# Transformer layer: quantised cross product, causal self-attention, LoRA-merged feed-forward projection

A Trainium2 kernel in raw Bass, and a series of changes to it. Each change is traced through the code, then its result is given.

The kernel works through eight pairs of batch items: each engine runs its own instruction stream, all but sync with a `pair` function, and the streams are joined only by counting semaphores. Sync streams context chunks through `raw` and weights through four `stage` slots, ACT makes quantised codes, fp16 high parts and the softmax exponentials, DVE makes low parts, norms, rotary embedding and the rest of softmax, and the tensor engine runs matmuls and transposes. Pair 0 also finishes converting the weights, while the cross product of pair i + 1 is prepared inside pair i. Buffers are shared: `stage` covers `vv`, `vs`, `pr` and `pt`, and `rope` also holds `q8_tile`, `c_h` and `c_l`. Gpsimd adds the output bias and stores each attention result to DRAM, after which a second phase merges the LoRA weights and applies the feed-forward layer.

## The inputs

The reference program's inputs, by name, type and shape:

~~~text
x: float32 [16, 64, 1024]
ctx_4096: float32 [16, 1024, 1024]
L0_xattn_x1_scale: float32 [1]
L0_xattn_x1_zp: float32 [1]
L0_xattn_x2_scale: float32 [1]
L0_xattn_x2_zp: float32 [1]
L0_attn_qkv_w: float32 [1024, 3072]
L0_attn_qkv_b: float32 [3072]
L0_attn_out_w: float32 [1024, 1024]
L0_attn_out_b: float32 [1024]
L0_ffn_W: float32 [1024, 1024]
L0_ffn_bias: float32 [1024]
L0_ffn_A: float32 [16, 16, 1024]
L0_ffn_Bf: float32 [16, 1024, 16]
L0_ffn_coeffs: float32 [16]
L0_ffn_scales: float32 [16]
~~~

## The kernel

This version passes the check below.

~~~python
from contextlib import ExitStack
import numpy as np
import concourse.bass as bass
from concourse import mybir
P = 128
BATCH, SEQ, DM = 16, 64, 1024
CTX = 1024
HEADS, DH = 32, 32
HALF = DH // 2
PAIRS = BATCH // 2
KC = DM // P
NT = 512
RANK = 256
CHUNKS = 2 * CTX // P
GROUPS = 4
HPG = HEADS // GROUPS
EPS = 1e-5
MASK = -66504.0
QMAX = 255.0
QMID = 128.0
XSC, WSC, CSC = 64.0, 64.0, 16.0
RAW, U8, QR = 2, 4, 4
RSQRT_MAGIC = 0x5F3759DF
W_QKV, W_ALL = 24, 32
STATS_LINKS = 14
F32, F16 = mybir.dt.float32, mybir.dt.float16
I32, U8T = mybir.dt.int32, mybir.dt.uint8
ALU = mybir.AluOpType
ACT = mybir.ActivationFunctionType
AX = mybir.AxisListType
C_ID, C_MASK, C_COS, C_SIN, C_SCAL, C_END = 0, 128, 192, 224, 256, 260
def build(nc, x, ctx_in, consts, scal, qkv_w, out_w, bias_rows, out_bias, ffn_wt, ffn_bias, lora_a, lora_b, lora_w, out):
    x_pair = x.rearrange("(i b) t d -> i (b t) d", b=2)
    out_pair = out.rearrange("(i b) t d -> i (b t) d", b=2)
    ctx_v = ctx_in.rearrange("(i b) (c p) n -> i b c p n", b=2, p=P)
    x2_dram = nc.dram_tensor("x2_scratch", (PAIRS, P, DM), F32, kind="Internal").ap()
    es = ExitStack()
    with es:
        def sb(name, shape, dt):
            return es.enter_context(nc.sbuf_tensor(name, shape, dt))
        def sem(name):
            return es.enter_context(nc.semaphore(name))
        wq_h = sb("wq_h", [P, KC, 3 * DM], F16)
        wq_l = sb("wq_l", [P, KC, 3 * DM], F16)
        wo_h = sb("wo_h", [P, KC, DM], F16)
        wo_l = sb("wo_l", [P, KC, DM], F16)
        xa = sb("xa", [P, DM], F32)
        xb = sb("xb", [P, DM], F32)
        lnt = sb("lnt", [P, DM], F32)
        q1t = sb("q1t", [P, KC, 2, 2, SEQ], F16)
        xn_h = sb("xn_h", [P, KC, P], F16)
        xn_l = sb("xn_l", [P, KC, P], F16)
        raw = sb("raw", [P, RAW, DM], F32)
        code8 = sb("code8", [P, U8, DM], U8T)
        code16 = sb("code16", [P, QR, DM], F16)
        rope = sb("rope", [P, 4, NT], F32)
        at = sb("at", [P, 6 * DM], F32)
        cst = sb("cst", [P, C_END], F32)
        bias_t = sb("bias_t", [P, 2, NT], F16)
        ones_t = sb("ones_t", [P, P], F16)
        outb = sb("outb", [P, DM], F32)
        st = sb("st", [P, 2, 6], F32)
        mv = sb("mv", [P, 2], F32)
        nw = sb("nw", [P, 4], F32)
        rs1 = sb("rs1", [P, 1], F32)
        qc = sb("qc", [P, 4], F32)
        smx = sb("smx", [P, 2, HPG], F32)
        ssum = sb("ssum", [P, 2, HPG], F32)
        lw = sb("lw", [P, 2, 2], F32)
        qkt = at[:, 0:2 * DM].rearrange("p (j c) -> p j c", j=4)
        vv = at[:, 2 * DM:3 * DM]
        vs = at[:, 3 * DM:4 * DM]
        pr = at[:, 4 * DM:5 * DM].rearrange("p (j c) -> p j c", j=2)
        pt = at[:, 5 * DM:6 * DM].rearrange("p (j c) -> p j c", j=2)
        stage = at[:, 2 * DM:6 * DM].rearrange("p (j c) -> p j c", j=4)
        c_hl = rope[:, 0:2, :].bitcast(F16)
        c_h = c_hl[:, 0, :].rearrange("p (m t) -> p m t", m=KC)
        c_l = c_hl[:, 1, :].rearrange("p (m t) -> p m t", m=KC)
        ident = cst[:, C_ID:C_ID + P]
        mask = cst[:, C_MASK:C_MASK + SEQ].unsqueeze(1).to_broadcast([P, HPG, SEQ])
        cosb = cst[:, C_COS:C_COS + DH].unsqueeze(1).to_broadcast([P, NT // DH, DH])
        sin_lo = cst[:, C_SIN:C_SIN + HALF].unsqueeze(1).to_broadcast([P, NT // DH, HALF])
        sin_hi = cst[:, C_SIN + HALF:C_SIN + DH].unsqueeze(1).to_broadcast([P, NT // DH, HALF])
        s1, z1 = cst[:, C_SCAL:C_SCAL + 1], cst[:, C_SCAL + 1:C_SCAL + 2]
        s2, z2 = cst[:, C_SCAL + 2:C_SCAL + 3], cst[:, C_SCAL + 3:C_SCAL + 4]
        w32 = wq_l[:, :, :].rearrange("p k n -> p (k n)").bitcast(F32)
        la = w32[:, 0:2 * DM].rearrange("p (j d) -> p j d", j=2)
        lb = w32[:, 2 * DM:4 * DM].rearrange("p (j d) -> p j d", j=2)
        wt = w32[:, 4 * DM:12 * DM].rearrange("p (k d) -> p k d", k=KC)
        w16 = wq_h[:, :, :].rearrange("p k n -> p (k n)")
        wf_h = w16[:, 0:8 * DM].rearrange("p (k d) -> p k d", k=KC)
        wf_l = w16[:, 8 * DM:16 * DM].rearrange("p (k d) -> p k d", k=KC)
        tail32 = w16[:, 16 * DM:24 * DM].bitcast(F32)
        fbias = tail32[:, 0:DM]
        xs = [tail32[:, DM:2 * DM], tail32[:, 2 * DM:3 * DM]]
        q1v = q1t[:, :, :, :, :].rearrange("p k b h t -> p (k b h t)")
        yn_h = [xn_h[:, :, :], q1v[:, 0:DM].rearrange("p (k t) -> p k t", k=KC)]
        yn_l = [xn_l[:, :, :], q1v[:, DM:2 * DM].rearrange("p (k t) -> p k t", k=KC)]
        yo = [xa[:, :], xb[:, :]]
        D = [es.enter_context(nc.psum_tensor(f"dense{n}", [P, NT], F32)) for n in range(2)]
        T = [es.enter_context(nc.psum_tensor(f"turn{n}", [P, NT], F32)) for n in range(2)]
        S = [es.enter_context(nc.psum_tensor(f"score{n}", [P, NT], F32)) for n in range(2)]
        X = [es.enter_context(nc.psum_tensor(f"cross{n}", [P, NT], F32)) for n in range(2)]
        s_cst = sem("s_cst")
        s_brow = sem("s_brow")
        s_bset = sem("s_bset")
        s_bhi = sem("s_bhi")
        s_blo = sem("s_blo")
        s_x = sem("s_x")
        s_raw = [sem(f"s_raw{n}") for n in range(RAW)]
        s_stg = [sem(f"s_stg{n}") for n in range(4)]
        s_whi = sem("s_whi")
        s_wlo = sem("s_wlo")
        s_dv = sem("s_dv")
        s_qc = sem("s_qc")
        s_a = sem("s_a")
        s_xn = sem("s_xn")
        s_at = sem("s_at")
        s_ah = sem("s_ah")
        s_al = sem("s_al")
        s_xt = sem("s_xt")
        s_xh = sem("s_xh")
        s_xl = sem("s_xl")
        s_u8 = sem("s_u8")
        s_q = sem("s_q")
        s_cmm = sem("s_cmm")
        s_ce = sem("s_ce")
        s_cp = sem("s_cp")
        s_qkv = sem("s_qkv")
        s_rt = sem("s_rt")
        s_qr = sem("s_qr")
        s_qkt = sem("s_qkt")
        s_qke = sem("s_qke")
        s_v = sem("s_v")
        s_vs = sem("s_vs")
        s_sc = sem("s_sc")
        s_mask = sem("s_mask")
        s_sub = sem("s_sub")
        s_exp = sem("s_exp")
        s_p = sem("s_p")
        s_pt = sem("s_pt")
        s_pte = sem("s_pte")
        s_pv = sem("s_pv")
        s_ch = sem("s_ch")
        s_cl = sem("s_cl")
        s_out = sem("s_out")
        s_o = sem("s_o")
        s_st = sem("s_st")
        s_ld2 = sem("s_ld2")
        s_lb = sem("s_lb")
        s_wf = sem("s_wf")
        s_wsum = sem("s_wsum")
        s_wfh = sem("s_wfh")
        s_wfl = sem("s_wfl")
        s_x2 = [sem(f"s_x2{n}") for n in range(2)]
        s_n3 = sem("s_n3")
        s_yt = sem("s_yt")
        s_yh = sem("s_yh")
        s_yl = sem("s_yl")
        s_ffn = sem("s_ffn")
        s_res = sem("s_res")
        s_end = [sem(f"s_end{n}") for n in range(2)]
        block = es.enter_context(nc.Block())
        def wait(eng, semaphore, value):
            if not isinstance(value, int) or value > 0:
                eng.wait_ge(semaphore, value)
        def stage_slot(j):
            if j < W_QKV:
                return j % 4, j // 4
            return 2 + j % 2, W_QKV // 4 + (j - W_QKV) // 2
        def stage_before(j):
            s, n = stage_slot(j)
            earlier = [k for k in range(j) if stage_slot(k)[0] == s]
            return earlier[-1] if earlier else None
        def weight_parts(j):
            kc, col = j % KC, j // KC
            if col < 3:
                return wq_h[:, kc, col * DM:(col + 1) * DM], wq_l[:, kc, col * DM:(col + 1) * DM]
            return wo_h[:, kc, :], wo_l[:, kc, :]
        @block.sync
        def _(sp):
            def load_chunk(i, c):
                wait(sp, s_u8, CHUNKS * i + c + 1 - RAW)
                sp.dma_start(raw[:, c % RAW, :], ctx_v[i, c // KC, c % KC, :, :]).then_inc(s_raw[c % RAW], 16)
            def load_weight(j):
                s, _ = stage_slot(j)
                prev = stage_before(j)
                if prev is not None:
                    wait(sp, s_wlo, prev + 1)
                kc, col = j % KC, j // KC
                src = qkv_w[kc * P:(kc + 1) * P, col * DM:(col + 1) * DM] if col < 3 else out_w[kc * P:(kc + 1) * P, :]
                sp.dma_start(stage[:, s, :], src).then_inc(s_stg[s], 16)
            for c in range(CHUNKS):
                load_chunk(0, c)
                load_weight(c)
            for j in range(16, 20):
                load_weight(j)
            for c in range(3):
                load_chunk(1, c)
            for j in range(20, W_QKV):
                load_weight(j)
            for c, js in ((3, (24, 25)), (4, ()), (5, (26, 27)), (6, ()), (7, (28, 29, 30, 31))):
                load_chunk(1, c)
                for j in js:
                    load_weight(j)
            for c in range(8, CHUNKS):
                load_chunk(1, c)
            with sp.Fori(1, PAIRS - 1) as i:
                for c in range(CHUNKS):
                    load_chunk(i + 1, c)
            wait(sp, s_qkv, 6 * PAIRS)
            sp.dma_start(la, lora_a.rearrange("(j p) d -> p j d", p=P)).then_inc(s_ld2, 16)
            sp.dma_start(lb, lora_b.rearrange("(j p) d -> p j d", p=P)).then_inc(s_ld2, 16)
            sp.dma_start(lw[:, :, :], lora_w.rearrange("(j p) c -> p j c", p=P)).then_inc(s_ld2, 16)
            sp.dma_start(fbias, ffn_bias.rearrange("(a n) -> a n", a=1).to_broadcast([P, DM])).then_inc(s_ld2, 16)
            wt_v = ffn_wt.rearrange("(k p) n -> p k n", p=P)
            for h in range(2):
                sp.dma_start(wt[:, 4 * h:4 * h + 4, :], wt_v[:, 4 * h:4 * h + 4, :]).then_inc(s_ld2, 16)
            def load_x2(t, s):
                wait(sp, s_res, 2 * t - 2)
                sp.dma_start(xs[s], x2_dram[t, :, :]).then_inc(s_x2[s], 16)
            wait(sp, s_st, 16 * PAIRS)
            load_x2(0, 0)
            load_x2(1, 1)
            with sp.Fori(1, PAIRS // 2) as j:
                for s in range(2):
                    load_x2(2 * j + s, s)
        @block.gpsimd
        def _(pool):
            pool.dma_start(xa[:, :], x_pair[0, :, :]).then_inc(s_x, 16)
            wait(pool, s_cst, 48)
            wait(pool, s_blo, 64)
            def pair(i, more):
                wait(pool, s_ce, 4 * (i + 1))
                wait(pool, s_st, 16 * i)
                pool.tensor_tensor(xb[:, :], xa[:, :], outb[:, :], ALU.add).then_inc(s_cp, 1)
                if more:
                    wait(pool, s_cp, i + 1)
                    wait(pool, s_xn, i + 1)
                    pool.dma_start(xa[:, :], x_pair[i + 1, :, :]).then_inc(s_x, 16)
                wait(pool, s_o, 2 * (i + 1))
                pool.dma_start(x2_dram[i, :, :], xb[:, :]).then_inc(s_st, 16)
            pair(0, True)
            with pool.Fori(1, PAIRS - 1) as i:
                pair(i, True)
            pair(PAIRS - 1, False)
            wait(pool, s_st, 16 * PAIRS)
            with pool.Fori(0, PAIRS // 2) as j:
                for s in range(2):
                    wait(pool, s_res, 4 * j + 2 * s + 2)
                    pool.dma_start(out_pair[2 * j + s, :, :], yo[s]).then_inc(s_end[s], 16)
            for s in range(2):
                wait(pool, s_end[s], 16 * (PAIRS // 2))
        @block.scalar
        def _(act):
            act.dma_start(cst[:, 0:C_SCAL], consts).then_inc(s_cst, 16)
            act.dma_start(cst[:, C_SCAL:C_END], scal).then_inc(s_cst, 16)
            act.dma_start(outb[:, :], out_bias.rearrange("(a n) -> a n", a=1).to_broadcast([P, DM])).then_inc(s_cst, 16)
            wait(act, s_bset, 1)
            for j in range(4):
                act.dma_start(lnt[32 * j:32 * j + 2, :], bias_rows[2 * j:2 * j + 2, :]).then_inc(s_brow, 16)
            wait(act, s_brow, 64)
            act.activation(bias_t[:, :, :].rearrange("p a n -> p (a n)"), lnt[:, :], ACT.Copy, scale=WSC).then_inc(s_bhi, 1)
            wait(act, s_bset, 2)
            xb16 = xb[:, :].bitcast(F16)
            for j in range(4):
                act.dma_start(bias_t[32 * j + 1:32 * j + 2, :, :],
                              xb16[32 * j:32 * j + 1, 0:DM].rearrange("p (a n) -> p a n", a=2)).then_inc(s_blo, 16)
            def weight_hi(j):
                s, n = stage_slot(j)
                wait(act, s_stg[s], 16 * (n + 1))
                act.activation(weight_parts(j)[0], stage[:, s, :], ACT.Copy, scale=WSC).then_inc(s_whi, 1)
            def quantise(i, c):
                wait(act, s_raw[c % RAW], 16 * ((CHUNKS // RAW) * i + c // RAW + 1))
                wait(act, s_q, CHUNKS * i + c + 1 - U8)
                act.activation(code8[:, c % U8, :], raw[:, c % RAW, :], ACT.Identity,
                               scale=qc[:, 1:2], bias=z2).then_inc(s_u8, 1)
            def x_high(i, e):
                wait(act, s_xt, 2 * i + e + 1)
                act.activation(xn_h[:, 4 * e:4 * e + 4, :].rearrange("p k t -> p (k t)"), T[e][:, :],
                               ACT.Copy).then_inc(s_xh, 1)
            def a_high(i, e):
                wait(act, s_at, 2 * i + e + 1)
                act.activation(q1t[:, 4 * e:4 * e + 4, :, 0, :],
                               T[e][:, :].rearrange("p (k b t) -> p k b t", k=4, b=2), ACT.Copy).then_inc(s_ah, 1)
            def qk_evac(i, j):
                wait(act, s_qkt, 4 * i + j + 1)
                act.activation(qkt[:, j, :], T[j % 2][:, :], ACT.Copy).then_inc(s_qke, 1)
            def v_evac(i, n):
                wait(act, s_qkv, 6 * i + 5 + n)
                wait(act, s_wlo, W_QKV)
                act.activation(vv[:, n * NT:(n + 1) * NT], D[n][:, :], ACT.Copy, scale=1.0 / (XSC * WSC)).then_inc(s_v, 1)
            def v_swap(i):
                wait(act, s_v, 2 * i + 2)
                act.dma_start(vs[0:SEQ, :], vv[SEQ:P, :]).then_inc(s_vs, 16)
                act.dma_start(vs[SEQ:P, :], vv[0:SEQ, :]).then_inc(s_vs, 16)
            def exponent(i, g):
                wait(act, s_sub, 4 * i + g + 1)
                act.activation(pr[:, g % 2, :], pr[:, g % 2, :], ACT.Exp).then_inc(s_exp, 1)
            def p_evac(i, g):
                wait(act, s_pt, 4 * i + g + 1)
                wait(act, s_pv, 4 * i + g - 1)
                act.activation(pt[:, g % 2, :], T[g % 2][:, :], ACT.Copy).then_inc(s_pte, 1)
            def c_high(i, e):
                wait(act, s_pv, 4 * i + 4)
                act.activation(c_h[:, e::2, :], D[e][:, :].rearrange("p (m t) -> p m t", m=4), ACT.Copy,
                               scale=CSC).then_inc(s_ch, 1)
            def pair(i, ahead, weights):
                for e in range(2):
                    x_high(i, e)
                def q(*cs):
                    if ahead:
                        for c in cs:
                            quantise(i + 1, c)
                def w(*js):
                    if weights:
                        for j in range(*js):
                            weight_hi(j)
                q(0, 1)
                qk_evac(i, 0)
                w(16, 20)
                q(2)
                qk_evac(i, 1)
                w(20, 24)
                q(3)
                w(24, 26)
                if ahead:
                    a_high(i + 1, 0)
                    a_high(i + 1, 1)
                q(4, 5)
                qk_evac(i, 2)
                v_evac(i, 0)
                w(26, 28)
                q(6, 7)
                qk_evac(i, 3)
                w(28, 30)
                v_evac(i, 1)
                v_swap(i)
                w(30, 32)
                exponent(i, 0)
                q(8)
                exponent(i, 1)
                q(9)
                p_evac(i, 0)
                q(10, 11)
                p_evac(i, 1)
                exponent(i, 2)
                exponent(i, 3)
                q(12, 13)
                p_evac(i, 2)
                q(14, 15)
                p_evac(i, 3)
                c_high(i, 0)
                c_high(i, 1)
            wait(act, s_qc, 1)
            a_high(0, 0)
            a_high(0, 1)
            for c in range(CHUNKS):
                quantise(0, c)
                weight_hi(c)
            pair(0, True, True)
            with act.Fori(1, PAIRS - 1) as i:
                pair(i, True, False)
            pair(PAIRS - 1, False, False)
            for u in range(2 * KC):
                wait(act, s_wsum, u + 1)
                act.activation(wf_h[:, u // 2, u % 2 * NT:(u % 2 + 1) * NT], wt[:, u // 2, u % 2 * NT:(u % 2 + 1) * NT],
                               ACT.Copy, scale=WSC).then_inc(s_wfh, 1)
            def y_high(t, s):
                for e in range(2):
                    wait(act, s_yt, 2 * t + e + 1)
                    act.activation(yn_h[s][:, 4 * e:4 * e + 4, :].rearrange("p k t -> p (k t)"), T[e][:, :],
                                   ACT.Copy).then_inc(s_yh, 1)
            with act.Fori(0, PAIRS // 2) as j:
                for s in range(2):
                    y_high(2 * j + s, s)
        @block.vector
        def _(dve):
            links = {"base": 0, "n": 0}
            def link(ins):
                links["n"] += 1
                ins.then_inc(s_dv, 1)
                wait(dve, s_dv, links["base"] + links["n"])
            def mean_rstd(src, scale):
                dve.bn_stats(st[:, 0, :], src[:, 0:NT])
                link(dve.bn_stats(st[:, 1, :], src[:, NT:DM]))
                dve.memset(nw[:, 3:4], 0.0)
                link(dve.bn_aggr(mv[:, :], st[:, :, :].rearrange("p a b -> p (a b)")))
                v, y, t = nw[:, 1:2], nw[:, 0:1], nw[:, 2:3]
                link(dve.tensor_scalar(v, mv[:, 1:2], EPS, None, ALU.add))
                link(dve.tensor_scalar(t.bitcast(I32), v.bitcast(I32), 1, None, ALU.logical_shift_right))
                link(dve.tensor_scalar(y.bitcast(I32), t.bitcast(I32), -1.0, float(RSQRT_MAGIC), ALU.mult, ALU.add))
                for n in range(3):
                    link(dve.scalar_tensor_tensor(t, y, v, y, ALU.mult, ALU.mult))
                    link(dve.tensor_scalar(t, t, -0.5, 1.5, ALU.mult, ALU.add))
                    link(dve.scalar_tensor_tensor(y, y, scale if n == 2 else 1.0, t, ALU.mult, ALU.mult))
            def norm1(i):
                wait(dve, s_x, 16 * (i + 1))
                mean_rstd(xa[:, :], 1.0)
                wait(dve, s_xt, 2 * i)
                link(dve.tensor_scalar(lnt[:, :], xa[:, :], mv[:, 0:1], nw[:, 0:1], ALU.subtract, ALU.mult))
                q8 = q8_tile
                wait(dve, s_qr, 4 * i - 2)
                link(dve.tensor_scalar(q8, lnt[:, :], qc[:, 0:1], z1, ALU.mult, ALU.add))
                dve.tensor_scalar(lnt[:, :], q8, z1, None, ALU.subtract, ALU.add, accum_out=rs1[:, :]).then_inc(s_a, 1)
                wait(dve, s_a, i + 1)
                link(dve.tensor_scalar(rs1[:, :], rs1[:, :], qc[:, 3:4], None, ALU.mult))
                link(dve.tensor_scalar(xa[:, :], xa[:, :], rs1[:, :], None, ALU.add))
            def norm2(i):
                wait(dve, s_ce, 4 * i + 4)
                mean_rstd(xa[:, :], XSC)
                wait(dve, s_at, 2 * i + 2)
                dve.tensor_scalar(lnt[:, :], xa[:, :], mv[:, 0:1], nw[:, 0:1], ALU.subtract, ALU.mult).then_inc(s_xn, 1)
            def x_low(i, e):
                wait(dve, s_xh, 2 * i + e + 1)
                dve.tensor_tensor(xn_l[:, 4 * e:4 * e + 4, :].rearrange("p k t -> p (k t)"), T[e][:, :],
                                  xn_h[:, 4 * e:4 * e + 4, :].rearrange("p k t -> p (k t)"), ALU.subtract).then_inc(s_xl, 1)
            def a_low(i, e):
                wait(dve, s_ah, 2 * i + e + 1)
                dve.tensor_tensor(q1t[:, 4 * e:4 * e + 4, :, 1, :],
                                  T[e][:, :].rearrange("p (k b t) -> p k b t", k=4, b=2),
                                  q1t[:, 4 * e:4 * e + 4, :, 0, :], ALU.subtract).then_inc(s_al, 1)
            def weight_lo(j):
                s, _ = stage_slot(j)
                wait(dve, s_whi, j + 1)
                dve.scalar_tensor_tensor(weight_parts(j)[1], stage[:, s, :], WSC, weight_parts(j)[0],
                                         ALU.mult, ALU.subtract).then_inc(s_wlo, 1)
            def codes(i, c):
                wait(dve, s_u8, CHUNKS * i + c + 1)
                wait(dve, s_cmm, CHUNKS * i + c + 1 - QR)
                dve.tensor_scalar(code16[:, c % QR, :], code8[:, c % U8, :], QMID, None, ALU.subtract).then_inc(s_q, 1)
            def cross_evac(i, b):
                wait(dve, s_cmm, CHUNKS * i + 8 * (b + 1))
                rows = slice(b * SEQ, (b + 1) * SEQ)
                for n in range(2):
                    dst = xa[rows, n * NT:(n + 1) * NT]
                    link(dve.scalar_tensor_tensor(dst, X[n][0:SEQ, :], qc[0:SEQ, 2:3], dst, ALU.mult, ALU.add))
                    dve.scalar_tensor_tensor(dst, X[n][SEQ:P, :], qc[SEQ:P, 2:3], dst, ALU.mult, ALU.add).then_inc(s_ce, 1)
            def rotate(i, j):
                wait(dve, s_qkv, 6 * i + j + 1)
                wait(dve, s_qr, 4 * i + j)
                src = D[j % 2][:, :].rearrange("p (h d) -> p h d", d=DH)
                t1 = rope[:, 0, :].rearrange("p (h d) -> p h d", d=DH)
                t2 = rope[:, 1, :].rearrange("p (h d) -> p h d", d=DH)
                dve.tensor_tensor(t1, src, cosb, ALU.mult)
                dve.tensor_tensor(t2[:, :, 0:HALF], src[:, :, HALF:DH], sin_lo, ALU.mult)
                dve.tensor_tensor(t2[:, :, HALF:DH], src[:, :, 0:HALF], sin_hi, ALU.mult).then_inc(s_rt, 1)
                wait(dve, s_rt, 4 * i + j + 1)
                wait(dve, s_qkt, 4 * i + j - 1)
                dve.tensor_tensor(rope[:, 2 + j % 2, :], rope[:, 0, :], rope[:, 1, :], ALU.add).then_inc(s_qr, 1)
            def softmax_in(i, g):
                p3 = pr[:, g % 2, :].rearrange("p (h k) -> p h k", k=SEQ)
                wait(dve, s_sc, 4 * i + g + 1)
                wait(dve, s_pt, 4 * i + g - 1)
                dve.scalar_tensor_tensor(p3, S[g % 2][:, :].rearrange("p (h k) -> p h k", k=SEQ), DH ** -0.5, mask,
                                         ALU.mult, ALU.add).then_inc(s_mask, 1)
                wait(dve, s_mask, 4 * i + g + 1)
                link(dve.tensor_reduce(smx[:, g % 2, :], p3, AX.X, ALU.max))
                dve.tensor_tensor(p3, p3, smx[:, g % 2, :].unsqueeze(2).to_broadcast([P, HPG, SEQ]),
                                  ALU.subtract).then_inc(s_sub, 1)
            def softmax_out(i, g):
                p3 = pr[:, g % 2, :].rearrange("p (h k) -> p h k", k=SEQ)
                wait(dve, s_exp, 4 * i + g + 1)
                link(dve.tensor_reduce(ssum[:, g % 2, :], p3, AX.X, ALU.add))
                link(dve.reciprocal(ssum[:, g % 2, :], ssum[:, g % 2, :]))
                dve.tensor_tensor(p3, p3, ssum[:, g % 2, :].unsqueeze(2).to_broadcast([P, HPG, SEQ]),
                                  ALU.mult).then_inc(s_p, 1)
            def c_low(i, e):
                wait(dve, s_ch, 2 * i + e + 1)
                dve.scalar_tensor_tensor(c_l[:, e::2, :], D[e][:, :].rearrange("p (m t) -> p m t", m=4), CSC,
                                         c_h[:, e::2, :], ALU.mult, ALU.subtract).then_inc(s_cl, 1)
            def out_evac(i, n):
                wait(dve, s_out, 2 * i + n + 1)
                wait(dve, s_cp, i + 1)
                dst = xb[:, n * NT:(n + 1) * NT]
                dve.scalar_tensor_tensor(dst, D[n][:, :], 1.0 / (CSC * WSC), dst, ALU.mult, ALU.add).then_inc(s_o, 1)
            def pair(i, ahead, weights):
                def q(*cs):
                    if ahead:
                        for c in cs:
                            codes(i + 1, c)
                def w(*js):
                    if weights:
                        for j in range(*js):
                            weight_lo(j)
                x_low(i, 0)
                x_low(i, 1)
                rotate(i, 0)
                w(16, 20)
                rotate(i, 1)
                w(20, 24)
                if ahead:
                    norm1(i + 1)
                rotate(i, 2)
                w(24, 26)
                q(0, 1, 2, 3)
                rotate(i, 3)
                if ahead:
                    a_low(i + 1, 0)
                    a_low(i + 1, 1)
                w(26, 28)
                q(4, 5, 6, 7)
                w(28, 32)
                wait(dve, s_wlo, W_ALL)
                softmax_in(i, 0)
                softmax_in(i, 1)
                softmax_out(i, 0)
                q(8)
                softmax_out(i, 1)
                if ahead:
                    cross_evac(i + 1, 0)
                softmax_in(i, 2)
                q(9)
                softmax_in(i, 3)
                softmax_out(i, 2)
                q(10, 11)
                softmax_out(i, 3)
                q(12, 13, 14, 15)
                c_low(i, 0)
                c_low(i, 1)
                if ahead:
                    cross_evac(i + 1, 1)
                    norm2(i + 1)
                out_evac(i, 0)
                out_evac(i, 1)
            dve.memset(lnt[:, :], 0.0).then_inc(s_bset, 1)
            dve.memset(ones_t[:, :], XSC)
            wait(dve, s_bhi, 1)
            dve.scalar_tensor_tensor(xb[:, :].bitcast(F16)[:, 0:DM], lnt[:, :], WSC,
                                     bias_t[:, :, :].rearrange("p a n -> p (a n)"), ALU.mult, ALU.subtract).then_inc(s_bset, 1)
            wait(dve, s_cst, 48)
            link(dve.reciprocal(qc[:, 0:1], s1))
            link(dve.reciprocal(qc[:, 1:2], s2))
            link(dve.tensor_tensor(qc[:, 2:3], s1, s2, ALU.mult))
            link(dve.tensor_scalar(qc[:, 3:4], z2, -1.0, QMID, ALU.mult, ALU.add))
            dve.tensor_tensor(qc[:, 3:4], qc[:, 3:4], qc[:, 2:3], ALU.mult).then_inc(s_qc, 1)
            wait(dve, s_qc, 1)
            q8_tile = rope[:, 0, :].bitcast(U8T)[:, 0:DM]
            norm1(0)
            a_low(0, 0)
            a_low(0, 1)
            for c in range(CHUNKS):
                codes(0, c)
                weight_lo(c)
                if c == 8:
                    cross_evac(0, 0)
            cross_evac(0, 1)
            norm2(0)
            per_pair = 2 * STATS_LINKS + 4 + 4 + 3 * GROUPS
            start = links["n"]
            def run(i, ahead, weights):
                links["base"], links["n"] = start + per_pair * i, 0
                pair(i, ahead, weights)
                assert not ahead or links["n"] == per_pair, links["n"]
            run(0, True, True)
            with dve.Fori(1, PAIRS - 1) as i:
                run(i, True, False)
            run(PAIRS - 1, False, False)
            wait(dve, s_ld2, 16 * 6)
            link(dve.tensor_tensor(lw[:, :, 0:1], lw[:, :, 0:1], lw[:, :, 1:2], ALU.mult))
            for j in range(2):
                dve.tensor_scalar(lb[:, j, :], lb[:, j, :], lw[:, j, 0:1], None, ALU.mult).then_inc(s_lb, 1)
            def merged_low(u):
                wait(dve, s_wfh, u + 1)
                cols = slice(u % 2 * NT, (u % 2 + 1) * NT)
                dve.scalar_tensor_tensor(wf_l[:, u // 2, cols], wt[:, u // 2, cols], WSC, wf_h[:, u // 2, cols],
                                         ALU.mult, ALU.subtract).then_inc(s_wfl, 1)
            def norm3(t, s, k):
                wait(dve, s_x2[s], 16 * (k + 1))
                mean_rstd(xs[s], XSC)
                wait(dve, s_yt, 2 * t)
                dve.tensor_scalar(lnt[:, :], xs[s], mv[:, 0:1], nw[:, 0:1], ALU.subtract, ALU.mult).then_inc(s_n3, 1)
                link(dve.tensor_tensor(xs[s], xs[s], fbias, ALU.add))
            def y_low(t, s):
                for e in range(2):
                    wait(dve, s_yh, 2 * t + e + 1)
                    dve.tensor_tensor(yn_l[s][:, 4 * e:4 * e + 4, :].rearrange("p k t -> p (k t)"), T[e][:, :],
                                      yn_h[s][:, 4 * e:4 * e + 4, :].rearrange("p k t -> p (k t)"),
                                      ALU.subtract).then_inc(s_yl, 1)
            def y_evac(t, s, k):
                for n in range(2):
                    wait(dve, s_ffn, 2 * t + n + 1)
                    if n == 0:
                        wait(dve, s_end[s], 16 * k)
                    cols = slice(n * NT, (n + 1) * NT)
                    dve.scalar_tensor_tensor(yo[s][:, cols], D[n][:, :], 1.0 / (XSC * WSC), xs[s][:, cols],
                                             ALU.mult, ALU.add).then_inc(s_res, 1)
            for u in range(2 * KC):
                wait(dve, s_wf, u + 1)
                cols = slice(u % 2 * NT, (u % 2 + 1) * NT)
                dve.tensor_tensor(wt[:, u // 2, cols], X[u % 2][:, :], wt[:, u // 2, cols], ALU.add).then_inc(s_wsum, 1)
                if u > 0:
                    merged_low(u - 1)
            merged_low(2 * KC - 1)
            norm3(0, 0, 0)
            y_low(0, 0)
            per_two = 2 * (STATS_LINKS + 1)
            start2 = links["base"] + links["n"]
            def two(j, last):
                links["base"], links["n"] = start2 + per_two * j, 0
                norm3(2 * j + 1, 1, j)
                y_low(2 * j + 1, 1)
                y_evac(2 * j, 0, j)
                if not last:
                    norm3(2 * j + 2, 0, j + 1)
                    y_low(2 * j + 2, 0)
                y_evac(2 * j + 1, 1, j)
                assert last or links["n"] == per_two, links["n"]
            two(0, False)
            with dve.Fori(1, PAIRS // 2 - 1) as j:
                two(j, False)
            two(PAIRS // 2 - 1, True)
        @block.tensor
        def _(pe):
            def turn(bank, src, e, done):
                for k in range(4):
                    c = (4 * e + k) * P
                    ins = pe.transpose(bank[:, k * P:(k + 1) * P], src[:, c:c + P], ident)
                ins.then_inc(done, 1)
            def dense(bank, a_h, a_l, w_h, w_l, col, started, between=()):
                between = list(between)
                for k in range(KC):
                    w_hi, w_lo = w_h[:, k, col:col + NT], w_l[:, k, col:col + NT]
                    pe.matmul(bank[:, :], a_h[:, k, :], w_hi, start=(k == 0 and not started), stop=False)
                    pe.matmul(bank[:, :], a_h[:, k, :], w_lo, start=False, stop=False)
                    ins = pe.matmul(bank[:, :], a_l[:, k, :], w_hi, start=False, stop=(k == KC - 1))
                    if k % 3 == 2 and between:
                        between.pop(0)()
                assert not between
                return ins
            def bias(bank, n):
                j = n % 4
                pe.matmul(bank[:, :], ones_t[32 * j:32 * j + 2, :], bias_t[32 * j:32 * j + 2, n // 4, :],
                          start=True, stop=False)
            def chunk(i, c):
                b, kc = c // KC, c % KC
                if c == 0:
                    wait(pe, s_al, 2 * (i + 1))
                    wait(pe, s_ce, 4 * i)
                if c == KC:
                    wait(pe, s_ce, 4 * i + 2)
                wait(pe, s_q, CHUNKS * i + c + 1)
                lhs = q1t[:, kc, b, :, :].rearrange("p h t -> p (h t)")
                for n in range(2):
                    ins = pe.matmul(X[n][:, :], lhs, code16[:, c % QR, n * NT:(n + 1) * NT],
                                    start=(kc == 0), stop=(kc == KC - 1))
                ins.then_inc(s_cmm, 1)
            def a_turn(i, e):
                wait(pe, s_a, i + 1)
                turn(T[e], lnt, e, s_at)
            def qk_turn(i, j, ahead):
                wait(pe, s_qr, 4 * i + j + 1)
                if j < 2:
                    wait(pe, s_xl, 2 * i + j + 1)
                elif ahead:
                    wait(pe, s_al, 2 * (i + 1) + j - 1)
                else:
                    wait(pe, s_qke, 4 * i + j - 1)
                turn(T[j % 2], rope[:, 2 + j % 2, :], 0, s_qkt)
            def qkv(i, j, between=()):
                n = [0, 2, 1, 3, 4, 5][j]
                if j < 2:
                    wait(pe, s_o, 2 * i - 1 + j)
                else:
                    wait(pe, s_rt, 4 * i + j - 1)
                bias(D[j % 2], n)
                dense(D[j % 2], xn_h, xn_l, wq_h, wq_l, n * NT, True, between).then_inc(s_qkv, 1)
            def scores(i, g):
                wait(pe, s_mask, 4 * i + g - 1)
                if g == 0:
                    wait(pe, s_qke, 4 * i + 4)
                rows = slice(32 * g, 32 * g + 32)
                for m in range(HPG):
                    c = (m % 4) * P
                    for b in range(2):
                        q_ap = qkt[rows, 2 * (m // 4), c + b * SEQ:c + (b + 1) * SEQ]
                        k_ap = qkt[rows, 2 * (m // 4) + 1, c + b * SEQ:c + (b + 1) * SEQ]
                        ins = pe.matmul(S[g % 2][b * SEQ:(b + 1) * SEQ, m * SEQ:(m + 1) * SEQ], q_ap, k_ap,
                                        start=True, stop=True)
                ins.then_inc(s_sc, 1)
            def p_turn(i, g):
                wait(pe, s_p, 4 * i + g + 1)
                if g < 2:
                    wait(pe, s_qke, 4 * i + 3 + g)
                else:
                    wait(pe, s_pte, 4 * i + g - 1)
                turn(T[g % 2], pr[:, g % 2, :], 0, s_pt)
            def values_due(i, g):
                wait(pe, s_pte, 4 * i + g + 1)
                if g == 0:
                    wait(pe, s_v, 2 * i + 2)
                    wait(pe, s_vs, 32 * (i + 1))
            def values(i, g):
                for m in range(HPG):
                    par, h = m % 2, 4 * m + g
                    rows = slice(par * SEQ, (par + 1) * SEQ)
                    for b in range(2):
                        v_ap = (vv if par == b else vs)[rows, h * DH:(h + 1) * DH]
                        c = (m // 2) * P + b * SEQ
                        ins = pe.matmul(D[par][32 * g:32 * g + 32, c:c + SEQ], v_ap, pt[rows, g % 2, c:c + SEQ],
                                        start=True, stop=True)
                ins.then_inc(s_pv, 1)
            def project(i, n):
                if n == 0:
                    wait(pe, s_cl, 2 * i + 2)
                dense(D[n], c_h, c_l, wo_h, wo_l, n * NT, False).then_inc(s_out, 1)
            def pair(i, ahead, weights):
                def c(*cs):
                    if ahead:
                        for n in cs:
                            chunk(i + 1, n)
                def later(*cs):
                    return [lambda n=n: c(n) for n in cs]
                wait(pe, s_xn, i + 1)
                wait(pe, s_al, 2 * (i + 1))
                for e in range(2):
                    wait(pe, s_pte, 4 * i - 1 + e)
                    turn(T[e], lnt, e, s_xt)
                wait(pe, s_xl, 2 * i + 2)
                wait(pe, s_wlo, 8) if weights else None
                qkv(i, 0)
                wait(pe, s_wlo, 16) if weights else None
                qkv(i, 1)
                qk_turn(i, 0, ahead)
                qkv(i, 2)
                qk_turn(i, 1, ahead)
                qkv(i, 3)
                if ahead:
                    for e in range(2):
                        wait(pe, s_qke, 4 * i + 1 + e)
                        a_turn(i + 1, e)
                qk_turn(i, 2, ahead)
                wait(pe, s_wlo, W_QKV) if weights else None
                qkv(i, 4, later(0, 1))
                qk_turn(i, 3, ahead)
                qkv(i, 5, later(2, 3))
                c(4)
                scores(i, 0)
                scores(i, 1)
                c(5, 6)
                p_turn(i, 0)
                scores(i, 2)
                values_due(i, 0)
                c(7)
                values(i, 0)
                p_turn(i, 1)
                c(8)
                scores(i, 3)
                values_due(i, 1)
                c(9)
                values(i, 1)
                p_turn(i, 2)
                c(10)
                values_due(i, 2)
                c(11)
                values(i, 2)
                p_turn(i, 3)
                values_due(i, 3)
                c(12)
                values(i, 3)
                c(13, 14, 15)
                wait(pe, s_wlo, W_ALL) if weights else None
                project(i, 0)
                project(i, 1)
            wait(pe, s_cst, 48)
            for e in range(2):
                a_turn(0, e)
            for n in range(CHUNKS):
                chunk(0, n)
            wait(pe, s_blo, 64)
            pair(0, True, True)
            with pe.Fori(1, PAIRS - 1) as i:
                pair(i, True, False)
            pair(PAIRS - 1, False, False)
            wait(pe, s_lb, 2)
            for u in range(2 * KC):
                if u >= 2:
                    wait(pe, s_wsum, u - 1)
                for j in range(2):
                    ins = pe.matmul(X[u % 2][:, :], la[:, j, u // 2 * P:(u // 2 + 1) * P],
                                    lb[:, j, u % 2 * NT:(u % 2 + 1) * NT], start=(j == 0), stop=(j == 1))
                ins.then_inc(s_wf, 1)
            def y_turn(t, first=False):
                wait(pe, s_n3, t + 1)
                for e in range(2):
                    wait(pe, s_pte, 4 * PAIRS) if first else wait(pe, s_yl, 2 * t - 1 + e)
                    turn(T[e], lnt, e, s_yt)
            def ffn(t, s):
                wait(pe, s_yl, 2 * t + 2)
                for n in range(2):
                    wait(pe, s_res, 2 * t - 1 + n)
                    dense(D[n], yn_h[s], yn_l[s], wf_h, wf_l, n * NT, False).then_inc(s_ffn, 1)
            y_turn(0, first=True)
            wait(pe, s_wfl, 2 * KC)
            wait(pe, s_o, 2 * PAIRS)
            def two(j, last):
                y_turn(2 * j + 1)
                ffn(2 * j, 0)
                if not last:
                    y_turn(2 * j + 2)
                ffn(2 * j + 1, 1)
            two(0, False)
            with pe.Fori(1, PAIRS // 2 - 1) as j:
                two(j, False)
            two(PAIRS // 2 - 1, True)
def _constants():
    t = np.arange(P) % SEQ
    inv = (1.0 / (np.float32(10000.0) ** (np.arange(HALF, dtype=np.float32) / np.float32(HALF)))).astype(np.float32)
    ang = t.astype(np.float32)[:, None] * inv[None, :]
    scale = np.float32(1.0 / (XSC * WSC))
    cos, sin = np.cos(ang).astype(np.float32) * scale, np.sin(ang).astype(np.float32) * scale
    mask = np.where(np.arange(SEQ)[None, :] <= t[:, None], 0.0, MASK).astype(np.float32)
    return np.concatenate([np.eye(P, dtype=np.float32), mask, cos, cos, -sin, sin], axis=1)
def kernel(**inputs):
    import concourse.bacc as bacc
    from concourse.bass_utils import run_bass_kernel_spmd
    a = {k: np.asarray(v) for k, v in inputs.items()}
    f = np.ascontiguousarray
    scal = np.concatenate([a[f"L0_xattn_{n}"].reshape(1, 1) for n in ("x1_scale", "x1_zp", "x2_scale", "x2_zp")], axis=1)
    blocks = np.concatenate([a["L0_attn_qkv_b"], np.zeros(2 * NT, np.float32)]).reshape(2, 4, NT)
    rows = blocks.transpose(1, 0, 2).reshape(4, 1, 2 * NT)
    arrays = {
        "x": f(a["x"]),
        "ctx": f(a["ctx_4096"]),
        "consts": _constants(),
        "scal": f(np.broadcast_to(scal, (P, 4))),
        "qkv_w": f(a["L0_attn_qkv_w"]),
        "out_w": f(a["L0_attn_out_w"]),
        "bias_rows": f(np.broadcast_to(rows, (4, 2, 2 * NT)).reshape(8, 2 * NT)),
        "out_bias": f(a["L0_attn_out_b"]),
        "ffn_wt": f(a["L0_ffn_W"].T),
        "ffn_bias": f(a["L0_ffn_bias"]),
        "lora_a": f(a["L0_ffn_A"].reshape(RANK, DM)),
        "lora_b": f(a["L0_ffn_Bf"].transpose(0, 2, 1).reshape(RANK, DM)),
        "lora_w": f(np.repeat(np.stack([a["L0_ffn_coeffs"], a["L0_ffn_scales"]], axis=1), RANK // 16, axis=0)),
    }
    nc = bacc.Bacc("TRN2", target_bir_lowering=False, num_devices=1)
    args = [nc.dram_tensor(f"in_{k}", v.shape, mybir.dt.from_np(v.dtype), kind="ExternalInput").ap()
            for k, v in arrays.items()]
    result = nc.dram_tensor("result", (BATCH, SEQ, DM), F32, kind="ExternalOutput").ap()
    build(nc, *args, result)
    r = run_bass_kernel_spmd(nc, [{f"in_{k}": v for k, v in arrays.items()}], core_ids=[0])
    return r.results[0]["result"]
~~~

## The check

Each version is built for the chip and then run in the instruction-level simulator with its race detector on. The run must end, and the outputs must be finite and agree with the reference within bounds. A version can fail by a data race (a PSUM bank conflict among them), a semaphore race, a deadlock, NaN or inf, wrong values, a read of memory that it has not written, or a refusal by the build. The simulator fills memory that was never written with NaN and refuses most reads of bytes that still belong to an earlier tile.

## Change 1, to the kernel above

~~~diff
--- before.py
+++ after.py
@@ -199,11 +199,15 @@
                 load_chunk(1, c)
             for j in range(20, W_QKV):
                 load_weight(j)
-            for c, js in ((3, (24, 25)), (4, ()), (5, (26, 27)), (6, ()), (7, (28, 29, 30, 31))):
+            for c in range(3, 8):
                 load_chunk(1, c)
-                for j in js:
-                    load_weight(j)
-            for c in range(8, CHUNKS):
+            for j in range(24, 28):
+                load_weight(j)
+            for c in range(8, 12):
+                load_chunk(1, c)
+            for j in range(28, W_ALL):
+                load_weight(j)
+            for c in range(12, CHUNKS):
                 load_chunk(1, c)
             with sp.Fori(1, PAIRS - 1) as i:
                 for c in range(CHUNKS):
@@ -240,8 +244,7 @@
                     pool.dma_start(xa[:, :], x_pair[i + 1, :, :]).then_inc(s_x, 16)
                 wait(pool, s_o, 2 * (i + 1))
                 pool.dma_start(x2_dram[i, :, :], xb[:, :]).then_inc(s_st, 16)
-            pair(0, True)
-            with pool.Fori(1, PAIRS - 1) as i:
+            with pool.Fori(0, PAIRS - 1) as i:
                 pair(i, True)
             pair(PAIRS - 1, False)
             wait(pool, s_st, 16 * PAIRS)
@@ -606,8 +609,7 @@
                     y_low(2 * j + 2, 0)
                 y_evac(2 * j + 1, 1, j)
                 assert last or links["n"] == per_two, links["n"]
-            two(0, False)
-            with dve.Fori(1, PAIRS // 2 - 1) as j:
+            with dve.Fori(0, PAIRS // 2 - 1) as j:
                 two(j, False)
             two(PAIRS // 2 - 1, True)
         @block.tensor
~~~

The change regroups the sync queue's loads so that `load_chunk(1, c)` for c = 3 to 7 precedes weights 24 to 27, and folds the peeled first iterations on gpsimd and vector into their loops. Two things are to be checked: whether every `s_u8` count awaited by `load_chunk` is reachable before ACT needs a weight queued behind it, and whether the folded loops' waits hold at index zero.

`load_chunk(1, c)` waits for `s_u8` at 16 + c + 1 - 2 = 15 + c, so chunks 3 to 7 ask for 18 to 22. On ACT the prologue's `quantise` calls give 16. In `pair(0, True, True)` the calls `q(0, 1)`, `q(2)` and `q(3)` bring 20, and the next line is `w(24, 26)`. There `weight_hi(24)` has slot 2 and n = 6, and waits for `s_stg[2]` at 112. Weights 2, 6, 10, 14, 18 and 22 supply 96; the seventh load of that slot is `load_weight(24)`.

The sync queue now puts `load_weight(24)` behind `load_chunk(1, 6)`, which waits for `s_u8` at 21. The 21st increment is `quantise(1, 4)` in `q(4, 5)`, behind `w(24, 26)` on ACT. Sync waits for ACT at 21 while ACT waits for sync at 112. DVE joins them at `weight_lo(24)`, which needs `s_whi` at 25.

At index zero the folded loops await 0 on `s_st` and `s_end[s]`, which always holds, and the `links` base equals `start2`. The circle in the loads alone stops the kernel.

Verdict: it deadlocks.

Result: the version deadlocked.

~~~text
DeadlockException: Deadlock detected!
simulate(): machine quiescent with 19 timeline(s) still parked — deadlock:
  core 0 I-1230: parked on SemWait { wait: SyncWait { sync_type: semaphore, id: 112, ant_name: Some("s_whi"), wait_mode: sem_ge_imm, wait_value: Some(25), wait_reg: None }, receive_overhead_ns: 7 }
  core 0 I-1232: parked on DeviceAcquire { device: Engine { engine: DVE, component: WAIT_STAGE }, role: OTHER, parts: DeviceParts { mask: 65535, mode: 0 } }
  core 0 I-1234: parked on DeviceAcquire { device: Engine { engine: DVE, component: WAIT_STAGE }, role: OTHER, parts: DeviceParts { mask: 65535, mode: 0 } }
  core 0 I-139: parked on SemWait { wait: SyncWait { sync_type: semaphore, id: 124, ant_name: Some("s_u8"), wait_mode: sem_ge_imm, wait_value: Some(21), wait_reg: None }, receive_overhead_ns: 0 }
[cut]
~~~

## Change 2, to the kernel above

~~~diff
--- before.py
+++ after.py
@@ -240,8 +240,7 @@
                     pool.dma_start(xa[:, :], x_pair[i + 1, :, :]).then_inc(s_x, 16)
                 wait(pool, s_o, 2 * (i + 1))
                 pool.dma_start(x2_dram[i, :, :], xb[:, :]).then_inc(s_st, 16)
-            pair(0, True)
-            with pool.Fori(1, PAIRS - 1) as i:
+            with pool.Fori(0, PAIRS - 1) as i:
                 pair(i, True)
             pair(PAIRS - 1, False)
             wait(pool, s_st, 16 * PAIRS)
@@ -400,7 +399,6 @@
                 wait(dve, s_xt, 2 * i)
                 link(dve.tensor_scalar(lnt[:, :], xa[:, :], mv[:, 0:1], nw[:, 0:1], ALU.subtract, ALU.mult))
                 q8 = q8_tile
-                wait(dve, s_qr, 4 * i - 2)
                 link(dve.tensor_scalar(q8, lnt[:, :], qc[:, 0:1], z1, ALU.mult, ALU.add))
                 dve.tensor_scalar(lnt[:, :], q8, z1, None, ALU.subtract, ALU.add, accum_out=rs1[:, :]).then_inc(s_a, 1)
                 wait(dve, s_a, i + 1)
@@ -606,8 +604,7 @@
                     y_low(2 * j + 2, 0)
                 y_evac(2 * j + 1, 1, j)
                 assert last or links["n"] == per_two, links["n"]
-            two(0, False)
-            with dve.Fori(1, PAIRS // 2 - 1) as j:
+            with dve.Fori(0, PAIRS // 2 - 1) as j:
                 two(j, False)
             two(PAIRS // 2 - 1, True)
         @block.tensor
~~~

The change folds the peeled first iterations of gpsimd's `pair` and vector's `two` into their loops, and removes the `s_qr` wait from `norm1`. Two things are to be checked: whether the folded loops' wait values and `links` base are right at index zero, and whether the write of `q8_tile` is ordered after the reads of `rope[:, 0, :]` in `rotate`.

Gpsimd's loop now runs i = 0 to 6, followed by `pair(PAIRS - 1, False)`. At i = 0 the register wait on `s_st` asks for 0 and passes; `s_ce` at 4, `s_cp` at 1, `s_xn` at 1 and `s_o` at 2 are the peeled call's values. In `two`, j = 0 gives the base `start2 + per_two * 0`, and the body makes 2 * (14 + 1) = 30 links, which is `per_two`. The wait on `s_end[s]` asks for 16 * 0. Three trips and the last call cover j = 0 to 3.

`q8_tile` is the first 1024 bytes of `rope[:, 0, :]`. Its last reader before `norm1(i + 1)` is the final add of `rotate(i, 1)`, on DVE as well. Between that add and the write stand fifteen `link` calls: 14 in `mean_rstd` and one on `lnt`. Each makes DVE wait for its own `s_dv` increment. The Trainium skill's page "VectorE: DVE Perf Modes" reports that a semaphore, or one intervening DVE op, removes even the stale read after a write between two ops of that engine. Here fifteen awaited ops stand between the read and the write, so the add has finished with its operands. The write follows the read.

Verdict: it passes the check.

Result: the version passed the check.

## Change 3, to the kernel above

~~~diff
--- before.py
+++ after.py
@@ -240,8 +240,7 @@
                     pool.dma_start(xa[:, :], x_pair[i + 1, :, :]).then_inc(s_x, 16)
                 wait(pool, s_o, 2 * (i + 1))
                 pool.dma_start(x2_dram[i, :, :], xb[:, :]).then_inc(s_st, 16)
-            pair(0, True)
-            with pool.Fori(1, PAIRS - 1) as i:
+            with pool.Fori(0, PAIRS - 1) as i:
                 pair(i, True)
             pair(PAIRS - 1, False)
             wait(pool, s_st, 16 * PAIRS)
@@ -323,7 +322,6 @@
                 qk_evac(i, 1)
                 w(20, 24)
                 q(3)
-                w(24, 26)
                 if ahead:
                     a_high(i + 1, 0)
                     a_high(i + 1, 1)
~~~

The change folds gpsimd's `pair(0, True)` into its loop and removes the call `w(24, 26)` from the scalar engine's `pair`. Two things are to be checked: whether gpsimd's waits on `s_ce`, `s_st`, `s_cp` and `s_xn` hold at index zero, and whether `s_whi`, `s_wlo` and `wo_h` still receive what `weight_lo`, `load_weight` and `project` need.

The folded loop runs `pair(i, True)` for i = 0 to 6. At i = 0 `s_st` is awaited at 0, which always holds. `s_ce` at 4 comes from the two `cross_evac(0, b)` calls with two increments each, `s_cp` at 1 from gpsimd's own add, and `s_xn` at 1 from `norm2(0)`. These waits hold.

On ACT, weights 0 to 23 raise `s_whi` to 24. The lines after `q(3)` are now the two `a_high` calls and `q(4, 5)`. DVE reaches `w(24, 26)` after `rotate(0, 2)`, and `weight_lo(24)` waits for `s_whi` at 25. ACT's next increment is `weight_hi(26)`, behind `q(4, 5)`. There `quantise(1, 4)` waits for `s_q` at 16 + 4 + 1 - 4 = 17. The prologue gave 16, and the 17th is `codes(1, 0)` in DVE's `q(0, 1, 2, 3)`, behind `w(24, 26)`. DVE waits for ACT and ACT for DVE.

A second fault is that `wo_h[:, 0, :]` and `wo_h[:, 1, :]` are never written. `project(0, 0)` would read them, but it needs `s_wlo` at 32 and the count stays at 24, so the deadlock is met first.

Verdict: it deadlocks.

Result: the version deadlocked.

~~~text
DeadlockException: Deadlock detected!
simulate(): machine quiescent with 16 timeline(s) still parked — deadlock:
  Core 0: DVE waits for ACT, ACT waits for DVE.
  The program has branches, so an instruction said to be still to come may never run.
  Core 0: DVE is stuck at I-1226 (TensorScalarPtr, kernel.py:424): s_whi (Sem112) is 24 and must be >= 25. ACT I-575 (Activation, kernel.py:271) would add 1, but comes 6 instructions after I-565, where ACT is stuck; 5 more instructions would add to it.
  Core 0: ACT is stuck at I-565 (Activation, kernel.py:275): s_q (Sem125) is 16 and must be >= 17. DVE I-1231 (TensorScalarPtr, kernel.py:429) would add 1, but comes 3 instructions after I-1226, where DVE is stuck; 31 more instructions would add to
~~~

## Change 4, on top of change 2

~~~diff
--- before.py
+++ after.py
@@ -240,7 +240,8 @@
                     pool.dma_start(xa[:, :], x_pair[i + 1, :, :]).then_inc(s_x, 16)
                 wait(pool, s_o, 2 * (i + 1))
                 pool.dma_start(x2_dram[i, :, :], xb[:, :]).then_inc(s_st, 16)
-            with pool.Fori(0, PAIRS - 1) as i:
+            pair(0, True)
+            with pool.Fori(1, PAIRS - 1) as i:
                 pair(i, True)
             pair(PAIRS - 1, False)
             wait(pool, s_st, 16 * PAIRS)
~~~

The change takes the first iteration of gpsimd's loop out again as `pair(0, True)` and starts the loop at 1. Two things are to be checked: whether each pair is run exactly once with unchanged counts on `s_x`, `s_cp` and `s_st`, and whether the first write of `xb` is ordered after the bias setup's use of it when `wait` skips the zero `s_st` value.

Gpsimd now issues `pair(0, True)`, then the loop for i = 1 to 6, then `pair(PAIRS - 1, False)` for i = 7: eight pairs, each once. The opening load of `xa` gives `s_x` 16 and the seven pairs with `more` set add 16 each, so it ends at 128, which is the 16 * (i + 1) that `norm1(7)` awaits. `s_cp` rises by one per pair to 8 and `s_st` by 16 to 128, the value awaited before the output loop. The counts are those of the version it starts from.

In `pair(0, True)` the value `16 * i` is the integer 0, and `wait` issues nothing for it; no store of `xb` precedes pair 0. The earlier users of `xb` are DVE's bias write, which raises `s_bset` to 2, and the four ACT DMAs that read `xb16` after waiting for that 2. Each DMA adds 16 to `s_blo`, and gpsimd passes `wait(pool, s_blo, 64)` before any pair. So all four reads have landed, and with them the write they depended on, when `pool.tensor_tensor` first writes `xb`.

Verdict: it passes the check.

Result: the version passed the check.

## Change 5, on top of change 2

~~~diff
--- before.py
+++ after.py
@@ -399,6 +399,7 @@
                 wait(dve, s_xt, 2 * i)
                 link(dve.tensor_scalar(lnt[:, :], xa[:, :], mv[:, 0:1], nw[:, 0:1], ALU.subtract, ALU.mult))
                 q8 = q8_tile
+                wait(dve, s_qr, 4 * i - 2)
                 link(dve.tensor_scalar(q8, lnt[:, :], qc[:, 0:1], z1, ALU.mult, ALU.add))
                 dve.tensor_scalar(lnt[:, :], q8, z1, None, ALU.subtract, ALU.add, accum_out=rs1[:, :]).then_inc(s_a, 1)
                 wait(dve, s_a, i + 1)
~~~

The change puts back the wait on `s_qr` for `4 * i - 2` in `norm1`, ahead of the write to `q8_tile`. Two things are to be checked: whether the `rotate` calls issued earlier on the vector engine bring `s_qr` to that count in every pair, and whether the negative value in `norm1(0)` is skipped by `wait`.

`rotate(i, j)` ends with an add that increments `s_qr`, four times per pair. `norm1(i + 1)` stands in `pair(i)` after `rotate(i, 0)` and `rotate(i, 1)`, so the count is 4 * i + 2 once their adds complete. The restored wait asks for 4 * (i + 1) - 2 = 4 * i + 2, the same number. Those adds need nothing queued behind the wait. `rotate(i, 1)` awaits `s_qkv` at 6 * i + 2, from `qkv(i, 1)`, whose `s_o` wait asks for 2 * i, delivered by the previous pair's `out_evac`. Its `s_qkt` wait asks for 4 * i, given by the previous pair's four `qk_turn` calls. The wait is reachable for every pair.

`norm1(0)` passes the Python integer 4 * 0 - 2 = -2. `wait` issues an instruction only if the value is not an integer or exceeds 0, so this call emits none. `norm1(1)` in `run(0, True, True)` passes 2. The loop starts at i = 1, so its register values run from 6 to 26, all positive. `run(PAIRS - 1, False, False)` calls no `norm1`.

Verdict: it passes the check.

Result: the version passed the check.
